# A change to a kernel

A Trainium2 kernel in raw Bass. Each change is traced through the code before it is run; then its result is given, and at the end why.

## The inputs

The reference program's inputs, by name, type and shape:

~~~text
x: float32 [16, 256, 256]
ctx_512: float32 [16, 256, 128]
L0_attn_Wq: float32 [256, 256]
L0_attn_Wk: float32 [256, 256]
L0_attn_Wv: float32 [256, 256]
L0_attn_lambda_params: float32 [4]
L0_attn_g1: float32 [256]
L0_attn_g2: float32 [16]
L0_attn_g3: float32 [256]
L0_attn_W1: float32 [256, 256]
L0_attn_W2: float32 [256, 256]
L0_xattn_Wq: float32 [256, 256]
L0_xattn_bq: float32 [256]
L0_xattn_Wk: float32 [128, 256]
L0_xattn_bk: float32 [256]
L0_xattn_Wv: float32 [128, 256]
L0_xattn_bv: float32 [256]
L0_ffn_wi: float32 [1024, 256]
L0_ffn_bi: float32 [1024]
L0_ffn_wo: float32 [256, 1024]
L0_ffn_bo: float32 [256]
L0_ffn_lora_A: float32 [8, 16, 256]
L0_ffn_lora_B: float32 [8, 1024, 16]
L0_ffn_gate_w: float32 [8, 256]
L0_ffn_gate_b: float32 [8]
~~~

## The kernel

This version passes the check below. Parts that the changes do not touch are left out, as marked.

~~~python
from contextlib import ExitStack
import numpy as np
import concourse.bass as bass
from concourse import mybir
F32 = mybir.dt.float32
F32R = mybir.dt.float32r
BF16 = mybir.dt.bfloat16
ALU = mybir.AluOpType
ACT = mybir.ActivationFunctionType
AX_X = mybir.AxisListType.X
P = 128
UNITS = 16
T = 256
TT = T // P
# ... lines 15 to 18 left out
KD = D // P
# ... lines 20 to 32 left out
EX, R = 8, 16
# ... lines 34 to 38 left out
class Unit:
    def __init__(self, pair, offset, least):
        self.pair, self.offset = pair, offset
        self.index = 2 * pair + offset
        self.slot = offset % 2
# ... lines 44 to 47 left out
    def later(self, n, units):
        return self.index + n < units
def nth(u, per_unit, k, loops=0):
    return u.index * per_unit + (k + loops * UNITS * per_unit)
# ... lines 52 to 57 left out
def over_units(eng, units, stages, first=0):
# ... lines 59 to 61 left out
    def step(t, pair=None):
        for lag, emit in stages:
            if pair is not None:
                emit(Unit(pair, t - lag, deepest - lag))
            elif 0 <= t - lag < units:
# ... lines 67 to 79 left out
def decoder(nc, x, ctx_512, Wq, Wk, Wv, lam, g1, g2, g3, W1, W2,
            xWq, xbq, xWk, xbk, xWv, xbv, wi, bi, wo, bo, lora_A, lora_B, gate_w, gate_b, out):
    assert x.shape == (UNITS, T, D)
    with ExitStack() as ctx:
        names = set()
        def sb(name, shape, dt=F32, where=ctx):
            return where.enter_context(nc.sbuf_tensor(name, shape, dt))
        def sem(name):
            assert name not in names
            names.add(name)
            return ctx.enter_context(nc.semaphore(name))
        pairs = [ctx.enter_context(nc.psum_tensor(f"banks{i}", [P, 2, 512], F32)) for i in range(4)]
        bank = [pairs[i // 2][:, i % 2] for i in range(8)]
# ... lines 93 to 101 left out
        laT = pair("laT", [P, KD, P])
        lbT = pair("lbT", [P, FF])
        gwT = pair("gwT", [P, KD, P])
        identf = sb("identf", [P, P])
# ... lines 106 to 110 left out
        gbrow = sb("gbrow", [P, EX])
# ... lines 112 to 121 left out
        tril = sb("tril", [P, EX, EX])
# ... lines 123 to 135 left out
        with ExitStack() as a:
# ... lines 137 to 146 left out
            nat["lb"] = sb("n_lb", [P, FT, EX, R], F32, a)
# ... lines 148 to 230 left out
        with ExitStack() as a:
# ... lines 232 to 236 left out
            c_mv = sb("c_mv", [P, TT, 2], F32, a)
            c_ve = sb("c_ve", [P, TT], F32, a)
            c_rs = sb("c_rs", [P, TT], F32, a)
            c_nm = sb("c_nm", [P, TT], F32, a)
            c_xn = sb("c_xn", [P, TT, D], F32, a)
            c_rr = sb("c_rr", [P, TT, D], F32, a)
            c_r = sb("c_r", [P, TT], F32, a)
            c_xT = pair("c_xT", [P, KD, T], a)
            c_ch = pair("c_ch", [P, TT, C], a)
            c_cT = pair("c_cT", [P, T], a)
            c_uT = pair("c_uT", [P, T], a)
            c_mx = sb("c_mx", [P, TT], F32, a)
            c_mr = sb("c_mr", [P, TT], F32, a)
            c_nb = sb("c_nb", [P, TT], F32, a)
            c_p = sb("c_p", [P, TT, T], F32, a)
            c_sum = sb("c_sum", [P, TT], F32, a)
            c_inv = sb("c_inv", [P, TT], F32, a)
            c_pT = pair("c_pT", [P, TT, T], a)
            c_oT = pair("c_oT", [P, T], a)
            c_y = sb("c_y", [P, 2, TT, D], F32, a)
            f_st = sb("f_st", [P, TT, 6], F32, a)
            f_mv = sb("f_mv", [P, TT, 2], F32, a)
            f_ve = sb("f_ve", [P, TT], F32, a)
            f_rs = sb("f_rs", [P, TT], F32, a)
            f_nm = sb("f_nm", [P, TT], F32, a)
            f_xn = sb("f_xn", [P, TT, D], F32, a)
            f_xT = [pair(f"f_xT{i}", [P, KD, T], a) for i in range(2)]
# ... lines 264 to 270 stand in the diff
            f_sh = sb("f_sh", [P, TT, EX], F32, a)
            f_ex = sb("f_ex", [P, TT, EX], F32, a)
            f_sm = sb("f_sm", [P, TT], F32, a)
            f_iv = sb("f_iv", [P, TT], F32, a)
            f_sc = sb("f_sc", [P, TT, EX], F32, a)
            f_gt = sb("f_gt", [P, TT, EX, EX], F32, a)
            f_eq = sb("f_eq", [P, TT, EX, EX], F32, a)
            f_rk = sb("f_rk", [P, TT, EX], F32, a)
            f_top = sb("f_top", [P, TT, EX], F32, a)
            f_vs = sb("f_vs", [P, 2, TT], F32, a)
            f_m = sb("f_m", [P, 2, TT, EX, R], BF16, a)
            f_ad = sb("f_ad", [P, 2, T], F32, a)
            f_xb = sb("f_xb", [P, 2, TT, D], F32, a)
            f_hT = pair("f_hT", [P, FT, T], a)
        c_xin = [sem(f"c_xin{i}") for i in range(2)]
        c_cin = [sem(f"c_cin{i}") for i in range(2)]
        c_stats, c_var, c_ved, c_rstd, c_nmrd, c_norm = (sem(n) for n in ("c_stats", "c_var", "c_var_eps", "c_rstd", "c_mean_rstd", "c_norm"))
        c_turned, c_hi, c_lo = sem("c_turned"), sem("c_hi"), sem("c_lo")
        c_xbd, c_rrd, c_rd = sem("c_xbd"), sem("c_rrd"), sem("c_rd")
        c_cturned, c_chi, c_clo = sem("c_cturned"), sem("c_chi"), sem("c_clo")
        c_cnhi, c_cnlo = sem("c_cnhi"), sem("c_cnlo")
        c_u, c_uhi, c_ulo = sem("c_u"), sem("c_uhi"), sem("c_ulo")
        c_s, c_mxd, c_mrd, c_nbd, c_pd, c_invd = sem("c_s"), sem("c_mxd"), sem("c_mrd"), sem("c_nbd"), sem("c_pd"), sem("c_invd")
        c_pturned, c_phi, c_plo = sem("c_pturned"), sem("c_phi"), sem("c_plo")
        c_o, c_ohi, c_olo = sem("c_o"), sem("c_ohi"), sem("c_olo")
# ... lines 296 to 302 stand in the diff
        s_bwide, s_brow, s_browd, s_borow = sem("bias_spread"), sem("bias_product"), sem("bias_row"), sem("out_bias")
        f_base, f_more, f_fed = sem("f_base"), sem("f_more"), sem("f_fed")
        f_h1d, f_hsd, f_hhi, f_hlo = sem("f_h1d"), sem("f_hsd"), sem("f_hhi"), sem("f_hlo")
        f_yd = sem("f_yd")
        def blocks(key, rows, k):
            return [nat[key][:, m, k * P:(k + 1) * P] for m in rows]
        jobs = []
        for k in range(KD):
            jobs.append((blocks("q", (0, 1), k) + blocks("k", (0, 1), k), wqkvT, ("heads", k), k))
        for k in range(KD):
            jobs.append((blocks("v", (0, 1), k), wqkvT, ("values", k), k))
        for key, dst in (("w1", w1T), ("w2", w2T)):
            jobs.append((blocks(key, (0, 1), 0) + blocks(key, (0, 1), 1), dst, None, None))
        EARLY = len(jobs)
        QKV = 2 * KD
        for k in range(KD):
            for half in range(2):
                jobs.append((blocks("wi", range(4 * half, 4 * half + 4), k), wiT, (k, 512 * half, 512 * half + 512), None))
        for j in range(0, FT, 2):
            jobs.append((blocks("wo", (0, 1), j) + blocks("wo", (0, 1), j + 1), woT, ("rows", j), None))
        jobs.append((blocks("la", (0,), 0) + blocks("la", (0,), 1), laT, None, None))
        jobs.append((blocks("gw", (0,), 0) + blocks("gw", (0,), 1), gwT, None, None))
        for half in range(2):
            jobs.append(([nat["lb"][:, j].rearrange("p e r -> p (e r)") for j in range(4 * half, 4 * half + 4)],
                         lbT, ("flat", 512 * half), None))
        def target(part, at):
            if at is None:
                return part[:, :, :].rearrange("p a b -> p (a b)")
            if at[0] == "heads":
                return part[:, at[1], 0:512].rearrange("p (c e h) -> p c h e", c=4, e=HD)
            if at[0] == "values":
                return part[:, at[1], 512:768].rearrange("p (h c e) -> p c h e", c=2, e=HD)
            if at[0] == "rows":
                return part[:, at[1]:at[1] + 2, :].rearrange("p a b -> p (a b)")
            if at[0] == "flat":
                return part[:, at[1]:at[1] + 512]
            return part[:, at[0], at[1]:at[2]]
# ... lines 340 to 347 left out
        f_chain = sem("f_chain")
# ... lines 349 to 359 left out
        def but_first_two(emit):
            return lambda u: None if isinstance(u.index, int) and u.index < 2 else emit(u)
        block = ctx.enter_context(nc.Block())
        @block.sync
        def _(sp):
# ... lines 365 to 367 left out
            def with_last(emit, units=UNITS):
                return lambda u: emit() if isinstance(u.index, int) and u.index == units - 1 else None
            def load_x(h):
                def emit(u):
# ... lines 372 to 374 left out
                    sp.dma_start(xin[:, u.slot, TT * h:TT * h + TT], x_s[u.index][:, TT * h:TT * h + TT]).then_inc(p_in[u.slot], 16)
# ... lines 376 to 379 left out
            for n, (dst, src) in enumerate(loads):
                sp.dma_start(dst[:, :, :], src).then_inc(s_w["qkv" if n < N_QKV else "early"], 16)
            sp.wait_ge(s_gclear, 1)
            late = [(nat["wi"][:, :, :], wi.rearrange("(m p) d -> p m d", p=P)),
                    (nat["wo"][:, :, :], wo.rearrange("(m p) f -> p m f", p=P)),
                    (nat["la"][:, 0, :], lora_A.rearrange("e r d -> (e r) d")),
                    (nat["gw"][0:EX, 0, :], gate_w)]
# ... lines 387 to 398 left out
            for e in range(EX):
                sp.dma_start(nat["lb"][:, :, e, :], lora_B[e].rearrange("(m p) r -> p m r", p=P)).then_inc(s_w["lb"], 16)
            rows = [
                     (g3row[:, :], g3.rearrange("(a n) -> a n", a=1).broadcast_to([P, D])),
                     (bvrow[:, :], xbv.rearrange("(a n) -> a n", a=1).broadcast_to([P, D])),
                     (gbrow[:, :], gate_b.rearrange("(a n) -> a n", a=1).broadcast_to([P, EX])),
# ... lines 405 to 436 left out
            def store_w(v):
                def emit(u):
# ... lines 439 to 443 left out
                    sp.dma_start(w_s[u.index, v], h_wn[:, u.slot, TT * v:TT * v + TT]).then_inc(stored[v], 16)
                return emit
            def load_w(u):
# ... lines 447 to 451 left out
                sp.dma_start(m_w[:, u.slot], tiles(w_d)[u.index]).then_inc(m_win[u.slot], 16)
            def load_mx(u):
# ... lines 454 to 456 left out
                sp.dma_start(m_x[:, u.slot], x_t[u.index]).then_inc(m_xin[u.slot], 16)
            def store_x1(u):
                sp.wait_ge(m_yd, nth(u, 1, 1))
                apart(sp)
                sp.dma_start(x1_t[u.index], m_y[:, u.slot]).then_inc(kept[u.slot], 16)
            def load_x1(u):
# ... lines 463 to 467 left out
                sp.dma_start(c_x[:, u.slot], x1_t[u.index]).then_inc(c_xin[u.slot], 16)
            def load_context(u):
# ... lines 470 to 474 left out
                sp.dma_start(c_c[:, u.slot], ctx_t[u.index]).then_inc(c_cin[u.slot], 16)
# ... lines 476 to 480 left out
            def opens(n):
                return lambda u: opening(mix, n) if u.index == SU - 1 else None
            def early_mix(u):
                if u.index == SU - 1:
# ... lines 485 to 498 left out
            def store_out(u):
                sp.wait_ge(f_yd, nth(u, 2, 2))
                apart(sp)
                sp.dma_start(out_t[u.index], f_xb[:, u.slot]).then_inc(stored[u.slot], 16)
# ... lines 503 to 506 left out
        def product(pe, acc, left, right, first=True, last=True, skip=False):
            for n, (a, b) in enumerate(((1, 0), (0, 1), (0, 0))):
                ins = pe.matmul(acc, left(a), right(b), start=first and n == 0, stop=last and n == 2,
                                skip_group_check=skip)
            return ins
        @block.tensor
        def _(pe):
            pe.wait_ge(s_const, 1)
            pe.wait_ge(s_w["qkv"], 16 * N_QKV)
            def turn_weights(first, last):
                for n in range(first, last):
# ... lines 518 to 521 left out
                    for i, b in enumerate(jobs[n][0]):
                        ins = pe.transpose(bank[(n + 2) % 4][:, i * P:(i + 1) * P], b, identf[:, :])
                    ins.then_inc(s_turn, 1)
            turn_weights(0, EARLY)
            for k in range(2):
                for m in range(2):
                    pe.transpose(bank[4][:, k * D + m * P:k * D + (m + 1) * P],
                                 nat["xq"][:, m, k * P:(k + 1) * P], identf[:, :])
            for k in range(2):
                ins = pe.transpose(bank[5][:, k * C:(k + 1) * C], nat["xk"][:, 0, k * P:(k + 1) * P], identf[:, :])
# ... lines 532 to 547 left out
            pe.wait_ge(s_w["lb"], 16 * EX)
            turn_weights(len(jobs) - 2, len(jobs))
            pe.wait_ge(s_wlo, len(jobs) - 2)
            def turn(dst, tile):
                for k in range(KD):
                    for i in range(TT):
                        ins = pe.transpose(dst[:, k * T + i * P:k * T + (i + 1) * P],
                                           tile[:, i, k * P:(k + 1) * P], identf[:, :])
                return ins
            def turn_x(k):
                def emit(u):
# ... lines 559 to 566 left out
                    for i in range(ST):
                        ins = pe.transpose(bank[XB[k]][:, i * P:(i + 1) * P], p_xn[:, i, k * P:(k + 1) * P], identf[:, :])
                    ins.then_inc(p_turned, 1)
                return emit
            def project(c):
                def emit(u):
# ... lines 573 to 578 left out
                    elif c == 2:
# ... lines 580 to 582 left out
                    for k in range(KD):
                        ins = product(pe, bank[QB[c]][:, :], lambda p: wqkvT[p][:, k, c * P:(c + 1) * P],
# ... lines 585 to 587 left out
            def project_v(b):
                def emit(u):
# ... lines 590 to 593 left out
                    for k in range(KD):
                        ins = product(pe, bank[VB[b]][:, :], lambda p: wqkvT[p][:, k, 512 + b * P:512 + (b + 1) * P],
# ... lines 596 to 638 left out
            def head_turn(q):
                def emit(u):
                    if q == 0:
                        pe.wait_ge(h_wTd, nth(u, SETS * ROUNDS, SETS * ROUNDS))
                    if q == 1:
                        if u.later(1, SU):
                            pe.wait_ge(p_elud, nth(u, 4, 8))
                        elif u.has(1):
# ... lines 647 to 651 left out
                    for n in range(4):
                        head = 4 * q + n
                        ins = pe.transpose(bank[TB[q]][:, n * P:(n + 1) * P],
                                           h_wT[:, u.slot, 2 * (head % (H // 2)) + head // (H // 2), :], identf[:, :])
# ... lines 656 to 662 left out
            def hidden(u):
# ... lines 664 to 666 left out
                for f in range(KD):
                    for k in range(KD):
                        ins = product(pe, bank[2 + u.slot][:, f * T:(f + 1) * T],
# ... lines 670 to 672 left out
            def mixed(u):
# ... lines 674 to 676 left out
                for i in range(TT):
                    for k in range(KD):
                        ins = product(pe, bank[4 + u.slot][:, i * D:(i + 1) * D],
# ... lines 680 to 683 left out
            def opens(n):
                return lambda u: opening(mix, n) if u.index == SU - 1 else None
# ... lines 686 to 691 left out
            def bias_product(u):
                if not isinstance(u.index, int) or u.index:
                    return
                pe.wait_ge(s_bwide, 1)
                for f in range(FT):
                    for part in range(2):
                        ins = pe.matmul(bank[7][:, 0:D], spread[:, f, :], woT[part][:, f, :].bitcast(F32),
                                        start=f == 0 and part == 0, stop=f == FT - 1 and part == 1)
                ins.then_inc(s_brow, 1)
            def turn_cx(u):
# ... lines 702 to 704 left out
            def turn_context(u):
# ... lines 706 to 708 left out
                for i in range(TT):
                    ins = pe.transpose(bank[3][:, i * P:(i + 1) * P], c_c[:, u.slot, i, :], identf[:, :])
                ins.then_inc(c_cturned, 1)
            def queries(u):
                pe.wait_ge(c_lo, nth(u, 1, 1))
                for k in range(KD):
                    ins = product(pe, bank[3][:, 0:T], lambda p: mT[p][:, k, :],
                                  lambda p: c_xT[p][:, k, :], k == 0, k == KD - 1)
                ins.then_inc(c_u, 1)
            def scores(u):
# ... lines 719 to 722 left out
                for i in range(TT):
                    ins = product(pe, bank[0][:, i * T:(i + 1) * T],
                                  lambda p: c_uT[p][:, i * P:(i + 1) * P],
                                  lambda p: c_cT[p][:, :])
                ins.then_inc(c_s, 1)
            def turn_p(u):
                pe.wait_ge(c_pd, nth(u, 2, 2))
                turn(bank[0], c_p).then_inc(c_pturned, 1)
            def value(u):
                pe.wait_ge(c_plo, nth(u, 1, 1))
                pe.wait_ge(c_cnlo, nth(u, 1, 1))
                if u.has(1):
                    pe.wait_ge(f_lo, nth(u, 1, 0))
                for k in range(TT):
                    ins = product(pe, bank[2][:, 0:T], lambda p: c_ch[p][:, k, :],
                                  lambda p: c_pT[p][:, k, :], k == 0, k == TT - 1)
                ins.then_inc(c_o, 1)
            def crossed(u):
                pe.wait_ge(c_olo, nth(u, 1, 1))
                for i in range(TT):
                    ins = product(pe, bank[0][:, i * D:(i + 1) * D],
                                  lambda p: c_oT[p][:, i * P:(i + 1) * P], lambda p: xwv[p][:, :])
                ins.then_inc(c_f, 1)
            def turn_f(u):
                pe.wait_ge(f_norm, nth(u, 1, 1))
                if u.has(1):
                    pe.wait_ge(f_adm, nth(u, 3, -1))
                turn(bank[2], f_xn).then_inc(f_turned, 1)
            def adapters_in(u):
# ... lines 752 to 768 stand in the diff
                    for i in range(TT):
                        ins = pe.matmul(bank[2][:, m * T + i * P:m * T + (i + 1) * P],
                                        f_m[:, m, i].rearrange("p e r -> p (e r)"), identb[:, :],
                                        start=True, stop=True)
                ins.then_inc(f_mT, 1)
            HB = (6, 5, 4, 5)
            def first(j):
                def emit(u):
                    pe.wait_ge(f_lo, nth(u, 1, 1))
                    if j == 3:
                        pe.wait_ge(f_hsd, nth(u, 4, 2))
                    elif u.has(1):
                        pe.wait_ge(f_hsd, nth(u, 4, (-3, 0, -1)[j]))
                    for c in range(2):
                        for k in range(KD):
                            product(pe, bank[HB[j]][:, c * T:(c + 1) * T],
                                    lambda p: wiT[p][:, k, (2 * j + c) * P:(2 * j + c + 1) * P],
                                    lambda p: f_xT[u.slot][p][:, k, :], c == 0 and k == 0, False, True)
                return emit
            def adapted(j):
                def emit(u):
                    pe.wait_ge(f_adlo, nth(u, 1, 1))
                    for c in range(2):
                        ins = product(pe, bank[HB[j]][:, c * T:(c + 1) * T],
                                      lambda p: lbT[p][:, (2 * j + c) * P:(2 * j + c + 1) * P],
                                      lambda p: f_adT[u.slot][p][:, 0, :], False, False, True)
                    ins.then_inc(f_base, 1)
                return emit
            def second(j):
                def emit(u):
                    pe.wait_ge(f_h1d, nth(u, 4, j + 1))
                    for c in range(2):
                        ins = product(pe, bank[HB[j]][:, c * T:(c + 1) * T],
                                      lambda p: lbT[p][:, (2 * j + c) * P:(2 * j + c + 1) * P],
                                      lambda p: f_adT[u.slot][p][:, 1, :], False, True, True)
                    ins.then_inc(f_more, 1)
                return emit
            def fed(j):
                def emit(u):
                    pe.wait_ge(f_hlo, nth(u, 4, j + 1))
                    if j == 0 and u.has(1):
                        pe.wait_ge(f_yd, nth(u, 2, 0))
                    for i in range(TT):
                        for f in (2 * j, 2 * j + 1):
                            ins = product(pe, bank[7][:, i * D:(i + 1) * D],
                                          lambda p: f_hT[p][:, f, i * P:(i + 1) * P],
                                          lambda p: woT[p][:, f, :], i == 0 and f == 0, f == FT - 1, True)
                    ins.then_inc(f_fed, 1)
# ... lines 817 to 823 stand in the diff
        def _(act):
            act.wait_ge(s_w["g1"], 16)
            def high_parts(first, last):
                for n in range(first, last):
                    blks, dst, at, k = jobs[n]
                    act.wait_ge(s_turn, n + 1)
                    act.activation(target(dst[0], at), from_bank(bank[(n + 2) % 4], blks, at), ACT.Copy,
                                   scale=g1c[:, k:k + 1] if k is not None else 1.0).then_inc(s_whi, 1)
            high_parts(0, EARLY)
            act.wait_ge(s_fold, 1)
            act.activation(flat(xqT[:, :, :]), bank[4][:, :], ACT.Copy).then_inc(s_foldc, 1)
            act.activation(flat(xkT[:, :, :]), bank[5][:, 0:2 * C], ACT.Copy).then_inc(s_foldc, 1)
            high_parts(EARLY, len(jobs) - 2)
            act.wait_ge(s_lam, 1)
            act.activation(lexp[:, :], lprod[:, :], ACT.Exp).then_inc(s_lamexp, 1)
            act.wait_ge(s_foldm, 1)
            act.activation(flat(mT[0][:, :, :]), bank[6][:, 0:2 * C], ACT.Copy).then_inc(s_folde, 1)
            act.activation(wbkrow[:, :], bank[7][:, 0:D], ACT.Copy).then_inc(s_folde, 1)
            act.activation(bqbk[:, :], bank[7][:, D:D + 1], ACT.Copy).then_inc(s_folde, 1)
            act.activation(bqk[:, :], bank[7][:, D + 8:D + 9], ACT.Copy).then_inc(s_folde, 1)
            act.activation(xwv[0][:, :], nat["xv"][:, 0, :], ACT.Copy).then_inc(s_folde, 1)
            high_parts(len(jobs) - 2, len(jobs))
            def p_split(k):
                def emit(u):
                    if k == 0 and u.has(1):
                        act.wait_ge(p_qkd, nth(u, 4, 0))
                        act.wait_ge(p_vd, nth(u, KD, 0))
                    act.wait_ge(p_turned, nth(u, KD, k + 1))
                    act.activation(p_xT[0][:, k, :], bank[XB[k]][:, :], ACT.Copy).then_inc(p_hi, 1)
# ... lines 853 to 862 left out
            def p_values(b):
                def emit(u):
# ... lines 865 to 867 left out
                    for c in range(SETS):
                        ins = act.activation(
                            p_v[:, u.slot, b, HT * TG * c:HT * TG * (c + 1)].rearrange("p (t i g) -> p t i g", t=TG, i=ST),
                            bank[VB[b]][:, :].rearrange("p (i t s g) -> p s t i g", i=ST, t=TG, s=SETS)[:, c], ACT.Copy)
                    ins.then_inc(p_vcopy, 1)
                return emit
            def head_rows(r, c):
                def emit(u):
# ... lines 876 to 880 left out
                    act.activation(to[:, :, PG * c + GR * r:PG * c + GR * r + GR],
                                   bank[4 + c][:, :].rearrange("p (g x) -> p x g", g=GR), ACT.Copy).then_inc(h_wTd, 1)
                return emit
            def head_natural(q):
                def emit(u):
# ... lines 886 to 891 left out
                    act.activation(to.rearrange("p i (h e) -> p i h e", e=HD), turned[:, :, :, 0:HD], ACT.Copy).then_inc(h_wnd, 1)
# ... lines 893 to 900 left out
            def m_split(u):
# ... lines 902 to 904 left out
                act.activation(flat(m_aT[u.slot][0][:, :, :]), bank[u.slot][:, :], ACT.Copy).then_inc(m_hi, 1)
            def m_gelus(u):
# ... lines 907 to 913 left out
                act.activation(flat(m_hT[u.slot][0][:, :, :]), m_g[:, :], ACT.Copy).then_inc(m_ghi, 1)
# ... lines 915 to 918 left out
            def opens(n):
                return lambda u: opening(mix, n) if u.index == SU - 1 else None
# ... lines 921 to 935 left out
            def c_context(u):
# ... lines 937 to 939 left out
                act.activation(c_cT[0][:, :], bank[3][:, 0:T], ACT.Copy).then_inc(c_chi, 1)
# ... lines 941 to 945 left out
            def c_split(u):
# ... lines 947 to 949 left out
                act.activation(flat(c_xT[0][:, :, :]), bank[3][:, :], ACT.Copy).then_inc(c_hi, 1)
            def c_exps(u):
                act.wait_ge(c_nbd, nth(u, 1, 1))
                if u.has(1):
                    act.wait_ge(c_pturned, nth(u, 1, 0))
                    act.wait_ge(c_invd, nth(u, 1, 0))
                for i in range(TT):
                    act.activation(c_p[:, i], bank[0][:, i * T:(i + 1) * T], ACT.Exp, bias=c_nb[:, i:i + 1],
                                   accum_out=c_sum[:, i:i + 1]).then_inc(c_pd, 1)
            def c_psplit(u):
                act.wait_ge(c_pturned, nth(u, 1, 1))
                if u.has(1):
                    act.wait_ge(c_o, nth(u, 1, 0))
                act.activation(flat(c_pT[0][:, :, :]), bank[0][:, :], ACT.Copy).then_inc(c_phi, 1)
            def c_osplit(u):
                act.wait_ge(c_o, nth(u, 1, 1))
                if u.has(1):
                    act.wait_ge(c_f, nth(u, 1, 0))
                act.activation(c_oT[0][:, :], bank[2][:, 0:T], ACT.Copy).then_inc(c_ohi, 1)
            def f_normalise(u):
                if u.has(1):
                    act.wait_ge(f_turned, nth(u, 1, 0))
                normalised(u, f_nmrd, f_nm, f_rs, c_y[:, u.slot], f_xn, f_norm)
            def f_split(u):
                act.wait_ge(f_turned, nth(u, 1, 1))
                if u.has(2):
                    act.wait_ge(f_base, nth(u, 4, -4))
                act.activation(flat(f_xT[u.slot][0][:, :, :]), bank[2][:, :], ACT.Copy).then_inc(f_hi, 1)
# ... lines 978 to 986 stand in the diff
                if u.has(1):
                    act.wait_ge(f_md, nth(u, 2, 0))
                act.activation(flat(f_ex[:, :, :]), flat(f_sh[:, :, :]), ACT.Exp).then_inc(f_exd, 1)
            def f_adhigh(u):
                act.wait_ge(f_adm, nth(u, 3, 3))
                if u.has(2):
                    act.wait_ge(f_more, nth(u, 4, -4))
                act.activation(flat(f_adT[u.slot][0][:, :, :]), flat(f_ad[:, :, :]), ACT.Copy).then_inc(f_adhi, 1)
            HB = (6, 5, 4, 5)
            def relu(j):
                def emit(u):
                    act.wait_ge(f_base, nth(u, 4, j + 1))
                    if j >= 2 or u.has(1):
                        act.wait_ge(f_hsd, nth(u, 4, j - 1))
                    for c in range(2):
                        f = 2 * j + c
                        ins = act.activation(f_h1[:, j % 2, c * T:(c + 1) * T], bank[HB[j]][:, c * T:(c + 1) * T],
                                             ACT.Relu, bias=bic[:, f:f + 1])
                    ins.then_inc(f_h1d, 1)
                return emit
            def high(j):
                def emit(u):
                    act.wait_ge(f_hsd, nth(u, 4, j + 1))
                    if u.has(1):
                        act.wait_ge(f_fed, nth(u, 4, j - 3))
                    elif j == 0:
                        act.wait_ge(m_yd, UNITS)
                    act.activation(flat(f_hT[0][:, 2 * j:2 * j + 2, :]), f_hs[:, j % 2], ACT.Copy).then_inc(f_hhi, 1)
                return emit
            def bias_copied(u):
                if not isinstance(u.index, int) or u.index:
                    return
                act.wait_ge(s_brow, 1)
                act.activation(brow[:, :], bank[7][:, 0:D], ACT.Copy).then_inc(s_browd, 1)
# ... lines 1021 to 1026 left out
        def _(dve):
# ... lines 1028 to 1031 left out
            dve.tensor_reduce(tokmask[:, :], identf[:, :].rearrange("p (j t) -> p t j", t=TG), AX_X, ALU.add).then_inc(s_mask, 1)
            dve.tensor_reduce(elow[:, :], identf[:, 0:P // 2], AX_X, ALU.add).then_inc(s_mask, 1)
# ... lines 1034 to 1036 left out
            dve.tensor_scalar(ehigh[:, :], elow[:, :], -1.0, 1.0, ALU.mult, ALU.add).then_inc(s_mask, 1)
# ... lines 1038 to 1098 left out
            def p_elus(c):
                def emit(u):
# ... lines 1101 to 1103 left out
                    dve.scalar_tensor_tensor(out=p_elu[:, c % 2], in0=bank[QB[c]][:, :], scalar=0.0,
                                             in1=p_exp[:, c % 2], op0=ALU.max, op1=ALU.add).then_inc(p_elud, 1)
                return emit
            def prepare_rest(u):
                if u.index:
# ... lines 1109 to 1120 left out
                dve.scalar_tensor_tensor(out=headfac[:, :], in0=elow[:, :], scalar=HEAD_SCALE, in1=ehigh[:, :],
                                         op0=ALU.mult, op1=ALU.add).then_inc(s_foldlo, 1)
# ... lines 1123 to 1152 left out
            def m_sum(u):
# ... lines 1154 to 1156 left out
                dve.tensor_tensor(flat(m_a2[:, u.slot]), flat(m_t3[:, :, :]), flat(m_at[:, :, :]), ALU.add).then_inc(m_a2d, 1)
# ... lines 1158 to 1162 left out
                dve.tensor_tensor(lo, m_g[:, :], hi.bitcast(F32), ALU.subtract).then_inc(m_glo, 1)
            def m_residual(u):
                dve.wait_ge(m_o, nth(u, 1, 1))
                dve.wait_ge(m_xad, nth(u, 1, 1))
                if u.has(2):
                    dve.wait_ge(kept[u.slot], u.turn * 16)
                dve.tensor_tensor(flat(m_y[:, u.slot]), bank[4 + u.slot][:, :], flat(m_xa[:, u.slot]), ALU.add).then_inc(m_yd, 1)
            mix = [(1, m_third), (1, m_sum), (3, m_residual), (0, m_heads), (1, m_low), (2, m_gsplit)]
            def head_sums(u):
                dve.wait_ge(h_sqd, nth(u, 1, 1))
                if u.has(1):
                    dve.wait_ge(h_msd, nth(u, 1, 0))
                dve.tensor_reduce(h_ss[:, :], flat(h_wT[:, u.slot, 0:H // 2, :]).rearrange("p (n e) -> p n e", e=HD),
                                  AX_X, ALU.add).then_inc(h_ssd, 1)
            def head_normal(u):
                dve.wait_ge(h_rhd, nth(u, ST, ST))
                rows = flat(h_wn[:, u.slot]).rearrange("p (n e) -> p n e", e=HD)
                dve.tensor_tensor(rows, rows, h_rh[:, :].rearrange("p (n o) -> p n o", o=1).broadcast_to([P, ST * H, HD]),
                                  ALU.mult).then_inc(h_n1d, 1)
            def opens(n):
                return lambda u: opening(mix, n) if u.index == SU - 1 else None
            over_all(SU, [(1, p_moments), (2, p_elus(0)), (1, p_normalise), (1, prepare_rest), (3, head_masked(0, 0)),
                          (3, head_masked(0, 1)), (5, head_normal), (2, p_elus(1)), (4, head_sums), (3, head_masked(1, 0)),
                          (3, head_masked(1, 1)), (2, p_elus(2)), (2, p_elus(3)), (1, p_low(0)), (1, p_low(1)), (2, opens(0)),
                          (3, opens(1)), (3, opens(2)), (4, opens(3)), (4, opens(4)), (4, opens(5))])
            spread = flat_x(f_xb)
            dve.wait_ge(s_w["rows"], 16 * N_ROWS)
# ... lines 1190 to 1195 stand in the diff
                if u.has(1):
                    dve.wait_ge(c_nmrd, nth(u, 1, 0))
                moments(u, c_stats, c_x[:, u.slot], c_st, c_mv, c_var)
            def c_low(u):
                low(u, c_hi, flat(c_xT[0][:, :, :]), flat(c_xT[1][:, :, :]), bank[3][:, :], c_lo)
            def c_clow(u):
                low(u, c_chi, c_cT[0][:, :], c_cT[1][:, :], bank[3][:, 0:T], c_clo)
            def c_usplit(u):
                dve.wait_ge(c_uhi, nth(u, 1, 1))
                dve.scalar_tensor_tensor(out=c_uT[1][:, :], in0=bank[3][:, 0:T], scalar=bqk[:, 0:1],
                                         in1=c_uT[0][:, :].bitcast(F32), op0=ALU.add,
                                         op1=ALU.subtract).then_inc(c_ulo, 1)
            def c_constant(u):
                dve.wait_ge(c_rrd, nth(u, 1, 1))
                dve.tensor_reduce(c_r[:, :], c_rr[:, :, :], AX_X, ALU.add).then_inc(c_rd, 1)
            def c_max(u):
                dve.wait_ge(c_s, nth(u, 1, 1))
                dve.tensor_reduce(c_mx[:, :], bank[0][:, :].rearrange("p (i k) -> p i k", i=TT),
                                  AX_X, ALU.max).then_inc(c_mxd, 1)
                dve.wait_ge(c_mxd, nth(u, 1, 1))
                dve.wait_ge(c_rd, nth(u, 1, 1))
                dve.scalar_tensor_tensor(out=c_mr[:, :], in0=c_r[:, :], scalar=bqbk[:, 0:1], in1=c_mx[:, :],
                                         op0=ALU.add, op1=ALU.add).then_inc(c_mrd, 1)
                dve.wait_ge(c_mrd, nth(u, 1, 1))
                if u.has(1):
                    dve.wait_ge(c_pd, nth(u, 2, 0))
                dve.scalar_tensor_tensor(out=c_nb[:, :], in0=c_r[:, :], scalar=bqbk[:, 0:1], in1=c_mr[:, :],
                                         op0=ALU.add, op1=ALU.subtract).then_inc(c_nbd, 1)
            def c_plow(u):
                dve.wait_ge(c_pd, nth(u, 2, 2))
                if u.has(1):
                    dve.wait_ge(c_yd, nth(u, 2, 0))
                dve.reciprocal(c_inv[:, :], c_sum[:, :]).then_inc(c_invd, 1)
                low(u, c_phi, flat(c_pT[0][:, :, :]), flat(c_pT[1][:, :, :]), bank[0][:, :], c_plo)
            def c_olow(u):
                low(u, c_ohi, c_oT[0][:, :], c_oT[1][:, :], bank[2][:, 0:T], c_olo)
            def c_residual(u):
                dve.wait_ge(c_f, nth(u, 1, 1))
                dve.wait_ge(c_xbd, nth(u, 1, 1))
                dve.wait_ge(c_invd, nth(u, 1, 1))
                if u.has(2):
                    dve.wait_ge(f_xbd, nth(u, 1, -1))
                    dve.wait_ge(f_norm, nth(u, 1, -1))
                for i in range(TT):
                    dve.scalar_tensor_tensor(out=c_y[:, u.slot, i], in0=bank[0][:, i * D:(i + 1) * D],
                                             scalar=c_inv[:, i:i + 1], in1=c_x[:, u.slot, i],
                                             op0=ALU.mult, op1=ALU.add).then_inc(c_yd, 1)
            def f_moments(u):
                dve.wait_ge(c_yd, nth(u, 2, 2))
                if u.has(1):
                    dve.wait_ge(f_nmrd, nth(u, 1, 0))
                moments(u, f_stats, c_y[:, u.slot], f_st, f_mv, f_var)
# ... lines 1248 to 1263 stand in the diff
                                  ALU.subtract).then_inc(f_top1, 1)
            def f_rank(u):
                dve.wait_ge(f_exd, nth(u, 1, 1))
                link(u, dve.tensor_reduce(f_sm[:, :], f_ex[:, :, :], AX_X, ALU.add))
                link(u, dve.reciprocal(f_iv[:, :], f_sm[:, :]))
                ins = dve.tensor_tensor(f_sc[:, :, :], f_ex[:, :, :],
                                        f_iv[:, :].rearrange("p (i o) -> p i o", o=1).broadcast_to([P, TT, EX]), ALU.mult)
                link(u, ins)
                mine = f_sc[:, :, :].rearrange("p i (e o) -> p i e o", o=1).broadcast_to([P, TT, EX, EX])
                other = f_sc[:, :, :].rearrange("p i (o j) -> p i o j", o=1).broadcast_to([P, TT, EX, EX])
                dve.tensor_tensor(f_gt[:, :, :, :], other, mine, ALU.is_gt)
                link(u, dve.tensor_tensor(f_eq[:, :, :, :], other, mine, ALU.is_equal))
                equal = f_eq[:, :, :, :].rearrange("p i e j -> p i (e j)")
                link(u, dve.tensor_tensor(equal, equal, tril[:, :, :].rearrange("p (o e) j -> p o (e j)", o=1)
                                          .broadcast_to([P, TT, EX * EX]), ALU.mult))
                link(u, dve.tensor_tensor(f_gt[:, :, :, :].rearrange("p i e j -> p (i e j)"),
                                          f_gt[:, :, :, :].rearrange("p i e j -> p (i e j)"),
                                          f_eq[:, :, :, :].rearrange("p i e j -> p (i e j)"), ALU.add))
                link(u, dve.tensor_reduce(f_rk[:, :, :].rearrange("p i e -> p (i e)"),
                                          f_gt[:, :, :, :].rearrange("p i e j -> p (i e) j"), AX_X, ALU.add))
                if u.has(1):
                    dve.wait_ge(f_mT, nth(u, 1, 0))
                rank = flat(f_rk[:, :, :]).rearrange("p (n o) -> p n o", o=1).broadcast_to([P, TT * EX, R])
                for m in range(2):
                    dve.tensor_scalar(f_m[:, m].rearrange("p i e r -> p (i e) r"), rank, float(m), None,
                                      ALU.is_equal).then_inc(f_md, 1)
            def f_gate(u):
                link(u, dve.scalar_tensor_tensor(out=flat(f_top[:, :, :]), in0=flat(f_rk[:, :, :]), scalar=1.5,
                                                 in1=flat(f_sc[:, :, :]), op0=ALU.is_lt, op1=ALU.mult))
                assert chain["n"] == LINKS
                if u.has(2):
                    dve.wait_ge(f_yd, nth(u, 2, -2))
                dve.tensor_reduce(f_vs[:, u.slot], f_top[:, :, :], AX_X, ALU.add).then_inc(f_vsd, 1)
# ... lines 1297 to 1299 left out
                for i in range(TT):
                    ins = dve.scalar_tensor_tensor(out=f_xb[:, u.slot, i], in0=borow[:, :], scalar=f_vs[:, u.slot, i:i + 1],
                                                   in1=c_y[:, u.slot, i], op0=ALU.mult, op1=ALU.add)
                ins.then_inc(f_xbd, 1)
            def f_masked(u):
                dve.wait_ge(f_mT, nth(u, 1, 1))
                dve.wait_ge(f_ad_, nth(u, 1, 1))
# ... lines 1307 to 1318 left out
            def total(j):
                def emit(u):
# ... lines 1321 to 1324 left out
                    for c in range(2):
                        f = 2 * j + c
                        ins = dve.scalar_tensor_tensor(out=f_hs[:, j % 2, c * T:(c + 1) * T], in0=bank[HB[j]][:, c * T:(c + 1) * T],
                                                       scalar=nbic[:, f:f + 1], in1=f_h1[:, j % 2, c * T:(c + 1) * T],
                                                       op0=ALU.max, op1=ALU.add)
                    ins.then_inc(f_hsd, 1)
                return emit
            def f_residual(u):
                dve.wait_ge(f_fed, nth(u, 4, 4))
                dve.wait_ge(f_xbd, nth(u, 1, 1))
                for i in range(TT):
                    dve.scalar_tensor_tensor(out=f_xb[:, u.slot, i], in0=bank[7][:, i * D:(i + 1) * D],
                                             scalar=f_vs[:, u.slot, i:i + 1], in1=f_xb[:, u.slot, i],
                                             op0=ALU.mult, op1=ALU.add).then_inc(f_yd, 1)
            def bias_made(u):
                if not isinstance(u.index, int) or u.index:
# ... lines 1341 to 1343 left out
                dve.scalar_tensor_tensor(out=borow[:, :], in0=borow[:, :], scalar=2.0, in1=brow[:, :],
                                         op0=ALU.mult, op1=ALU.add).then_inc(s_borow, 1)
# ... lines 1346 to 1353 left out
        def _(pool):
            pool.memset(identf[:, :], 0.0).then_inc(s_cleared, 1)
            pool.memset(tril[:, :, :], 1.0).then_inc(s_cleared, 1)
            pool.wait_ge(s_cleared, 2)
            pool.affine_select(out=identf[:, :], in_=identf[:, :], compare_op=ALU.not_equal, fill=1.0, base=0,
                               pattern=[[-1, P]], channel_multiplier=1).then_inc(s_const, 1)
            pool.affine_select(out=tril[:, :, :], in_=tril[:, :, :], compare_op=ALU.is_gt, fill=0.0, base=0,
                               pattern=[[1, EX], [-1, EX]], channel_multiplier=0)
            pool.wait_ge(s_const, 1)
            pool.tensor_copy(identb[:, :], identf[:, :])
            def rstd(u, step_sem, ready, src, scale, add, tmp, out_ap, width, done, loops=0):
                pool.wait_ge(*ready)
                apart(pool)
                pool.tensor_scalar(tmp, src, scale, add, ALU.mult, ALU.add).then_inc(step_sem, 1)
# ... lines 1368 to 1374 left out
            def p_final(c):
                def emit(u):
# ... lines 1377 to 1383 left out
                    pool.tensor_scalar(p_qk[:, u.slot, c], p_elu[:, c % 2], -1.0, headfac[:, 0:1] if c < KD else 1.0,
                                       ALU.add, ALU.mult).then_inc(p_fin, 1)
# ... lines 1386 to 1390 left out
            def m_with_x(u):
# ... lines 1392 to 1395 left out
                pool.tensor_tensor(flat(m_xa[:, u.slot]), flat(m_a2[:, u.slot]), flat(m_x[:, u.slot]), ALU.add).then_inc(m_xad, 1)
            mix = [(0, m_rthird), (1, m_with_x)]
            def head_mean(u):
# ... lines 1399 to 1402 left out
                pool.tensor_scalar(h_ms[:, :], h_ss[:, :], 1.0 / HD, RMS_EPS, ALU.mult, ALU.add).then_inc(h_msd, 1)
# ... lines 1404 to 1410 left out
            def opens(n):
                return lambda u: opening(mix, n) if u.index == SU - 1 else None
# ... lines 1413 to 1433 left out
            def c_natural(u):
# ... lines 1435 to 1439 left out
                pool.tensor_scalar(hi, flat(c_c[:, u.slot]), 1.0, 0.0, ALU.mult, ALU.add).then_inc(c_cnhi, 1)
                pool.wait_ge(c_cnhi, nth(u, 1, 1))
                pool.tensor_tensor(lo, flat(c_c[:, u.slot]), hi.bitcast(F32), ALU.subtract).then_inc(c_cnlo, 1)
            def c_with_bias(u):
                pool.wait_ge(c_norm, nth(u, 1, 1))
                for i in range(TT):
                    ins = pool.tensor_tensor(c_x[:, u.slot, i], c_x[:, u.slot, i], bvrow[:, :], ALU.add)
# ... lines 1447 to 1451 left out
            def remainder(j):
                def emit(u):
# ... lines 1454 to 1456 left out
                    elif j == 0:
# ... lines 1458 to 1483 left out
~~~

## The check

Each version is built for the chip and then run in the instruction-level simulator with its race detector on. The run must end, and the outputs must be finite and agree with the reference within bounds. A version can fail by a data race, a semaphore race, a deadlock, NaN or inf, wrong values, a read of memory that it has not written, or a refusal by the build. The simulator fills memory that was never written with NaN and refuses most reads of bytes that still belong to an earlier tile. The race detector takes semaphore waits and drains, with what follows from them, as order. Queue order serves between TensorE's matmuls and transposes, except in the row-tile case below; on another engine it does not order a compute instruction's write after an earlier compute instruction's read, whatever the distance. It also counts as data races, when nothing orders them, two engines on one PSUM bank and 32-partition quadrant, reads included; two matmuls from different row tiles of one tiling mode into one bank and quadrant; and two Pool instructions in which different Q7 cores both read or both write the same 16 partitions, the cores being counted from each operand's start partition. A wait on an engine's compute instruction covers its earlier compute instructions. Most reads of SBUF or PSUM bytes last written under another tensor's name are refused, padding included.

## Change 1, to the kernel above

~~~diff
--- before.py
+++ after.py
@@ -264,7 +264,6 @@
             f_adT = [pair(f"f_adT{i}", [P, 2, T], a) for i in range(2)]
             f_h1 = sb("f_h1", [P, 2, 512], F32, a)
             f_hs = sb("f_hs", [P, 2, 512], F32, a)
-            f_lT = sb("f_lT", [P, T], F32, a)
             f_a = sb("f_a", [P, T], F32, a)
             f_lg = sb("f_lg", [P, TT, EX], F32, a)
             f_mx = sb("f_mx", [P, TT], F32, a)
@@ -296,7 +295,7 @@
         c_f, c_yd = sem("c_f"), sem("c_yd")
         f_stats, f_var, f_ved, f_rstd, f_nmrd, f_norm = (sem(n) for n in ("f_stats", "f_var", "f_var_eps", "f_rstd", "f_mean_rstd", "f_norm"))
         f_turned, f_hi, f_lo = sem("f_turned"), sem("f_hi"), sem("f_lo")
-        f_la, f_lTd, f_ad_, f_lturned = sem("f_la"), sem("f_lTd"), sem("f_acopied"), sem("f_lturned")
+        f_la, f_ad_, f_lg1, f_beside = sem("f_la"), sem("f_acopied"), sem("f_logits"), sem("gate_beside")
         f_top1, f_exd, f_vsd, f_md = sem("f_top1"), sem("f_exd"), sem("f_vsd"), sem("f_md")
         f_mT, f_adm, f_adhi, f_adlo = sem("f_mT"), sem("f_adm"), sem("f_adhi"), sem("f_adlo")
         f_xbd = sem("f_xbd")
@@ -752,17 +751,20 @@
                 pe.wait_ge(f_lo, nth(u, 1, 1))
                 if u.has(1):
                     pe.wait_ge(f_top1, nth(u, 1, 0))
-                for n, w in enumerate((gwT, laT)):
+                    pe.wait_ge(f_ad_, nth(u, 1, 0))
+                elif isinstance(u.index, int):
+                    pe.wait_ge(f_beside, 1)
+                for i in range(TT):
                     for k in range(KD):
-                        ins = product(pe, bank[1][:, n * T:(n + 1) * T], lambda p: w[p][:, k, :],
-                                      lambda p: f_xT[u.slot][p][:, k, :], k == 0, k == KD - 1)
+                        for part in range(2):
+                            ins = pe.matmul(bank[1][:, i * 2 * EX:(i + 1) * 2 * EX - part * EX],
+                                            f_xT[u.slot][part][:, k, i * P:(i + 1) * P], gwT[0][:, k, 0:2 * EX - part * EX],
+                                            start=k == 0 and part == 0, stop=k == KD - 1 and part == 1, skip_group_check=True)
+                ins.then_inc(f_lg1, 1)
+                for k in range(KD):
+                    ins = product(pe, bank[1][:, T:2 * T], lambda p: laT[p][:, k, :],
+                                  lambda p: f_xT[u.slot][p][:, k, :], k == 0, k == KD - 1, True)
                 ins.then_inc(f_la, 1)
-            def turn_logits(u):
-                pe.wait_ge(f_lTd, nth(u, 1, 1))
-                pe.wait_ge(f_ad_, nth(u, 1, 1))
-                for i in range(TT):
-                    ins = pe.transpose(bank[1][:, i * P:(i + 1) * P], f_lT[:, i * P:(i + 1) * P], identf[:, :])
-                ins.then_inc(f_lturned, 1)
             def turn_masks(u):
                 pe.wait_ge(f_md, nth(u, 2, 2))
                 for m in range(2):
@@ -817,7 +819,7 @@
                 return emit
             over_units(pe, UNITS, [(4, fed(1)), (1, scores), (3, first(1)), (3, first(2)), (0, turn_context), (2, turn_f),
                                    (3, adapted(0)), (3, adapted(1)), (3, adapted(2)), (1, turn_p), (1, bias_product), (2, adapters_in),
-                                   (3, second(0)), (3, second(1)), (1, value), (0, turn_cx), (2, turn_logits), (4, fed(2)),
+                                   (3, second(0)), (3, second(1)), (1, value), (0, turn_cx), (4, fed(2)),
                                    (1, crossed), (3, first(3)), (4, fed(3)), (0, queries), (2, first(0)), (3, adapted(3)),
                                    (3, second(2)), (3, fed(0)), (3, second(3)), (2, turn_masks)])
         @block.scalar
@@ -978,9 +980,7 @@
             def f_adapters(u):
                 act.wait_ge(f_la, nth(u, 1, 1))
                 if u.has(1):
-                    act.wait_ge(f_lturned, nth(u, 1, 0))
                     act.wait_ge(f_adm, nth(u, 3, -1))
-                act.activation(f_lT[:, :], bank[1][:, 0:T], ACT.Copy).then_inc(f_lTd, 1)
                 act.activation(f_a[:, :], bank[1][:, T:2 * T], ACT.Copy).then_inc(f_ad_, 1)
             def f_exps(u):
                 act.wait_ge(f_top1, nth(u, 1, 1))
@@ -1190,6 +1190,7 @@
             for f in range(FT):
                 ins = dve.tensor_scalar(spread[:, f, :], identf[:, :], 0.0, bic[:, f:f + 1], ALU.mult, ALU.add)
             ins.then_inc(s_bwide, 1)
+            dve.tensor_copy(gwT[0][:, :, EX:2 * EX], gwT[1][:, :, 0:EX].bitcast(F32)).then_inc(f_beside, 1)
             over_units(dve, UNITS, mix, 6)
             def c_moments(u):
                 dve.wait_ge(c_xin[u.slot], landed(u))
@@ -1248,16 +1249,19 @@
             def f_low(u):
                 low(u, f_hi, flat(f_xT[u.slot][0][:, :, :]), flat(f_xT[u.slot][1][:, :, :]), bank[2][:, :], f_lo)
             chain = {"n": 0, "sem": f_chain}
-            LINKS = 10
+            LINKS = 11
             def link(u, ins):
                 chain["n"] += 1
                 ins.then_inc(chain["sem"], 1)
                 dve.wait_ge(chain["sem"], nth(u, LINKS, chain["n"]))
             def f_shift(u):
                 chain["n"] = 0
-                dve.wait_ge(f_lturned, nth(u, 1, 1))
-                link(u, dve.tensor_tensor(f_lg[:, :, :], bank[1][:, 0:TT * P].rearrange("p (i e) -> p i e", i=TT)[:, :, 0:EX],
+                dve.wait_ge(f_lg1, nth(u, 1, 1))
+                dve.wait_ge(f_ad_, nth(u, 1, 1))
+                both = bank[1][:, 0:TT * 2 * EX].rearrange("p (i e) -> p i e", i=TT)
+                link(u, dve.tensor_tensor(f_lg[:, :, :], both[:, :, EX:2 * EX],
                                           gbrow[:, :].rearrange("p (o e) -> p o e", o=1).broadcast_to([P, TT, EX]), ALU.add))
+                link(u, dve.tensor_tensor(f_lg[:, :, :], f_lg[:, :, :], both[:, :, 0:EX], ALU.add))
                 link(u, dve.tensor_reduce(f_mx[:, :], f_lg[:, :, :], AX_X, ALU.max))
                 dve.tensor_tensor(f_sh[:, :, :], f_lg[:, :, :],
                                   f_mx[:, :].rearrange("p (i o) -> p i o", o=1).broadcast_to([P, TT, EX]),
~~~

### Trace

1. The hunks, in order.
 - `f_lT` (256 fp32, 1 KiB per partition) is removed, so later `f_` tensors can move down.
 - Semaphores `f_lTd` and `f_lturned` go; `f_lg1` and `f_beside` come under new names. The total is unchanged.
 - `adapters_in` computes logits with tokens on partitions, into bank 1 columns 0 to 31, then `laT` into columns 256 to 511. It gains waits on `f_ad_` and `f_beside`. `turn_logits` is removed, from the stage list too.
 - `f_adapters` loses the `f_lturned` wait and the `f_lT` copy.
 - DVE copies `gwT[1][:, :, 0:8]` into `gwT[0][:, :, 8:16]`.
 - `LINKS` becomes 11; `f_shift` waits on `f_lg1` and `f_ad_` and adds two halves.

2. Do shapes and columns agree? `i=0`, part 0 writes `0:16` and part 1 writes `0:8`. `i=1` writes `16:32` and `16:24`. The stationary operand is `f_xT[u.slot][part][:, k, i*P:(i+1)*P]`, 128 features by 128 tokens; the moving one is 128 features by 16 or 8 experts. The output is tokens by experts, as `f_lg [P, TT, EX]` needs. `turn` puts feature block `k`, token tile `i` at `k*T + i*P`, matching the slice.

3. Is the sum complete? Columns 0 to 7 receive hi·hi and lo·hi over k=0,1; columns 8 to 15 receive hi·lo, provided `gwT[0]` holds low weights there. `f_shift` adds bias to the upper half, then the lower half. These are the same three terms `product` used; lo·lo was never included.

4. Do the accumulation flags survive sharing a bank? For `i=0` the four matmuls are: k=0 part 0 (start), k=0 part 1, k=1 part 0, k=1 part 1 (stop). Start clears the bank's written-bits and sets them on columns 0 to 15; the rest add. Start for `i=1` clears bits after group 0 is finished, and the Trainium skill's PSUM page says that this clears bits, not data. The `laT` start comes after both groups and does the same. No group is open when another starts, since TensorE matmuls complete in program order. The stop on only 8 columns has no effect on data, and `skip_group_check=True` is set.

5. Who writes `gwT[0][:, :, 8:16]`? ACT's `high_parts` fills the whole of `gwT[0]` for job `len(jobs)-3`. The low write of `gwT[1]` is in left-out lines, but PE has `pe.wait_ge(s_wlo, len(jobs) - 2)`, whose count takes in the gate job, before the unit loops. By the time DVE reaches the copy it has gone through `over_all`, whose waits follow from PE products issued after that wait. Both earlier writes are thus ordered before the copy by semaphores, not by DVE queue order alone. The low part is a remainder of the high one, so its writer also follows ACT.

6. Could PE read the columns before the copy? `adapters_in` for unit 0 has `u.has(1)` false and an integer index, so `pe.wait_ge(f_beside, 1)` runs; later units follow on PE's queue. DVE issues the copy before its `over_units(dve, UNITS, mix, 6)` with no new wait ahead of it, so PE is not waiting on something behind itself. No printed line reads the old columns 8 to 15 earlier.

7. Is the copy legal? Both operands are SBUF with P partitions, shape [P, 2, 8], in different tensors. Source viewed as F32 and destination in the pair's type matches `low`'s use of `hi.bitcast(F32)`. The value is already a rounded part.

8. Bank 1 reuse: unit u overwrites it after `f_top1 >= u` and `f_ad_ >= u`. `f_top1` is raised by the `f_sh` instruction, which comes after both PSUM reads, each waited by `link`. `f_ad_` is raised by ACT's read of columns 256 to 511. For u=1 both need 1, for u=8 both need 8, for u=15 both need 15. The `f_ad_` wait that stood in `turn_logits` is therefore replaced in time.

9. Within a unit, can DVE read bank 1 while PE or ACT is on it? `f_lg1` alone would permit that, as `laT` products follow it. The next line, `dve.wait_ge(f_ad_, nth(u, 1, 1))`, needs ACT's copy done, which needs `f_la`, raised by the last `laT` matmul. PE writes, ACT reads, DVE reads: a strict sequence.

10. Which order was lost with `turn_logits`? `f_lTd` and ACT's `f_lturned` protected `f_lT` and bank columns 0 to 255; both uses are gone. `f_a` is still protected by `f_adm` at 3u-1, and ACT's `f_la` wait is later on PE than the removed one. On PE, `crossed` has its own `c_olo` wait and precedes `turn_masks`, so bank 2 is safe. On DVE, `c_oT[1]` and `c_pT[1]` follow ACT's waits on `c_f` and `c_o` through `c_ohi` and `c_phi`; `f_m` still waits on `f_mT`.

11. Does the chain count match? `f_shift` has 3 links, `f_rank` 7 (sum, reciprocal, scale, equal, mask, add, rank), and `f_gate` 1: total 11. Unit 0 waits 1 to 11, unit 1 waits 12 to 22, unit 15 ends at 176. The assertion holds.

12. Is the in-place `f_lg` addition safe? Its input was written by the preceding instruction and `link` waits on it; the output has the same element addresses. The next unit's first write of `f_lg` follows `f_sh`'s read because `f_rank` waits on `f_exd`, which ACT raises after `f_top1`. Each `tensor_tensor` has one PSUM input.

13. Semaphore races? `f_lg1` has one producer, and its next increment follows `f_top1`, raised after DVE's wait. `f_ad_` has one producer and monotone thresholds. DVE's need for `f_ad_` existed before through `turn_logits`, so no new cycle arises.

14. Does moving later tensors down 1 KiB make an early write, such as `spread` in `f_xb`, land on a buffer of an earlier phase? Those allocations are left out, so this stays undecided; the printed lines show no overlap.

15. No fault is established. The riskiest new access is DVE's direct read of bank 1 beside the `laT` products, closed by `dve.wait_ge(f_ad_, nth(u, 1, 1))`; next is the widened `gwT[0]`, closed by `f_beside`. The residual doubt is the address shift. The forecast is a pass.

Verdict before the run: it passes the check (chance of passing: 82 in 100).

### Result

The version passed the check. It also gave the right result on a Trainium2 chip.

## Why change 1 passed

A near version failed with a data race:

~~~text
PsumBankConflict: PSUM bank conflict (core 0): DVE READ(banks0) and the earlier Activation READ(banks0) both use PSUM bank 1, partitions 0-31, and nothing orders them: the earlier instruction is Activation instruction #701 and engine DVE is only synchronized with Activation instructions through #700.
Prior Instruction I-7030 : ACT Activation wait:S[f_adm]>=44 out=[dt.float32@f_a_set:[[256, 128], [1, 256]]] in=[dt.float32@banks0_set+768:[[1024, 128], [1, 256]], 0, 1, 0] func=ActivationFunctionType.Copy  update:S[f_acopied]++1
[cut]
~~~

From that version to this one:

~~~diff
--- before.py
+++ after.py
@@ -1258,4 +1258,5 @@
                 chain["n"] = 0
                 dve.wait_ge(f_lg1, nth(u, 1, 1))
+                dve.wait_ge(f_ad_, nth(u, 1, 1))
                 both = bank[1][:, 0:TT * 2 * EX].rearrange("p (i e) -> p i e", i=TT)
                 link(u, dve.tensor_tensor(f_lg[:, :, :], both[:, :, EX:2 * EX],
~~~

Most exposed is the DVE read of bank 1 in `f_shift`. `f_lg1` is raised before the `laT` products, which write columns 256 to 511 of that bank; ACT then copies those columns to `f_a`. The logits sit in columns 0 to 31 of the same bank and quadrants, so disjoint columns do not help.

`dve.wait_ge(f_ad_, nth(u, 1, 1))` closes it: that copy first waits `f_la`, raised by the last `laT` matmul, so PE and ACT are both finished. In the kernel before, `turn_logits` waited on `f_ad_` and DVE waited on its `f_lturned`; the change removes that route.

The near version differs by this line only. Its message names a DVE read of bank 1 against an ACT read at `banks0` offset 768, which is 512 + 256, written to `f_a`. Its wait `S[f_adm]>=44` is 3·15 − 1, so the unit is 15. DVE was synchronized only through ACT instruction #700, one short of #701. The rule, two engines on one bank and quadrant with reads included, comes from the message, the stated check and the Trainium skill's PSUM page, which reports a real collision error on trn2. The near version on a chip: not run.

The trace in hindsight. The forecast was right. Step 9 decided it: it saw that `f_lg1` alone lets DVE into bank 1 and quoted the `f_ad_` line, the very line the near version lacks.

Recounted: 3 + 7 + 1 = 11 links, 16 · 11 = 176; bank 1 waits of 1, 8 and 15; `f_adm` at 3u − 1; columns 0 to 31 for the logits. Only a wording in step 2 is off: its "16 or 8 experts" are 16 or 8 columns, since `EX` is 8 and the wide operand holds high and low weights of the same 8 experts. 

Step 7's "matches `low`'s use of `hi.bitcast(F32)`" rests on a body left out; such F32 views are printed in the subtractions raising `m_glo`, `c_cnlo` and `c_ulo`. Step 5 rests partly on left-out lines for the low-part writer and `over_all`. For this check, the pass settles step 14's doubt over the address shift, and both of these.

To carry over. When a PSUM read is moved ahead of, or freed from, a transposing stage, list the waits that stage carried and check that the reader still waits for every engine using that bank and quadrant, readers of other columns included.
